# A change to a kernel

A Trainium2 kernel in raw Bass. Each change is traced through the code before it is run; then its result is given, and at the end why.

## The inputs

The reference program's inputs, by name, type and shape:

~~~text
L0_attn_x: float32 [2, 2048, 256]
L0_attn_means: float32 [8, 256]
L0_attn_prompt_weight: float32 [16, 256]
L0_attn_x_proj_weight: float32 [64, 256]
L0_attn_dt_projs_weight: float32 [256, 32]
L0_attn_dt_projs_bias: float32 [256]
L0_attn_A_logs: float32 [256, 16]
L0_attn_Ds: float32 [256]
L0_ffn_w_gate: float32 [256, 8]
L0_ffn_w1: float32 [8, 256, 512]
L0_ffn_w3: float32 [8, 256, 512]
L0_ffn_w2: float32 [8, 512, 256]
~~~

## The kernel

This version passes the check below. Parts that the changes do not touch are left out, as marked.

~~~python
from contextlib import ExitStack
import concourse.bass as bass
from concourse import mybir
F32 = mybir.dt.float32
U32 = mybir.dt.uint32
I32 = mybir.dt.int32
ALU = mybir.AluOpType
ACT = mybir.ActivationFunctionType
AX = mybir.AxisListType.X
P = 128
BATCH, LEN, D = 2, 2048, 256
TOK = BATCH * LEN
NT = TOK // P
KC = D // P
NB = 8
NS, DTR = 16, 32
NX = DTR + 2 * NS
E, H = 8, 512
HC = H // P
ROWW = D + 1
FT = (2 * TOK) // P + E - 1
FTP = FT + 1
CH = 512
NCH = TOK // CH
CPB = LEN // CH
TPC = CH // P
DG = 32
G = D // DG
NH = 4
RING = 4
SPI = G
SCAN_STEPS = (3, 4, 6, 7)
# ... lines 33 to 42 stand in the diff
    with ExitStack() as ctx:
        def sb(name, shape, dt=F32):
            return ctx.enter_context(nc.sbuf_tensor(name, shape, dt))
        def sem(name):
            return ctx.enter_context(nc.semaphore(name))
        def dram(name, shape):
            return nc.dram_tensor(name, shape, F32, kind="Internal").ap()
        xs_d = dram("xs_d", [TOK, D + 1])
# ... lines 51 to 57 stand in the diff
        dd = late[:, 0:2048].rearrange("p (s r c) -> p s r c", s=2, r=2)
        w1 = sb("w1", [P, E * KC * H])
        w3 = sb("w3", [P, E * KC * H])
        oh_b = [w3[:, h * GRP * 2 * FTP:(h + 1) * GRP * 2 * FTP].rearrange("p (t a j) -> p t a j", t=GRP, a=2)
                for h in range(HOT)]
        oh_a = [w3[:, 3456 + h * GRP * P:3456 + (h + 1) * GRP * P].rearrange("p (t j) -> p t j", t=GRP) for h in range(HOT)]
# ... lines 64 to 73 left out
        w2 = w2x[:, 0:E * HC * D]
# ... lines 75 to 78 left out
        idb = sb("idb", [P, TPC], U32)
        ids = sb("ids", [P, NT], U32)
        state = sb("state", [P, G * NH])
        keep = sb("keep", [P, NCH + 1])
# ... lines 83 to 97 stand in the diff
        flat = ring[:, :, :, :].rearrange("p a b c -> p (a b c)")
        def prep_buffers(v, el1, osort):
            return dict(xsr=v[:, 0:TPC * (D + 1)].rearrange("p (t c) -> p t c", c=D + 1),
                        xd=v[:, 2056:2056 + CH // 2], el=[v[:, 2568:3080], el1],
# ... lines 102 to 106 left out
        ut = [v.rearrange("p (k c) -> p k c", k=KC) for v in (pool[:, 1032:2056], flat[:, 1032:2056], flat[:, 6144:7168])]
# ... lines 108 to 119 left out
        def cut(n, parts=P):
            r = room[0] if room[0][1] + n <= room[0][2] else room[1]
            a = r[1]
            r[1] += n
            assert r[1] <= r[2]
            return r[0][0:parts, a:a + n]
# ... lines 126 to 132 stand in the diff
        lgT = cut(P)
        nat = cut(D * 3 + 64)
        stats = cut(2 * TPC * 6).rearrange("p (t c) -> p t c", c=6)
# ... lines 136 to 186 left out
        pd = fb[1]
        pt = ps("pt", 512)
        py = ps("py", 512)
        pz = py
        rows_ps = [(fa[0][:, :], fb[0][:, :]), (pb[:, 0:512], pb[:, 512:1024])]
# ... lines 192 to 210 stand in the diff
            eng.sem_inc(S["passed"], 1)
        def unit_index(chunk, g):
            return chunk * G + g
        def expert_turn(c, s):
            scans = len([m for m in SCAN_STEPS if m <= s])
            if isinstance(c, int) and c == 0:
                return s
            return c * (SPI + TPC) + (s + scans - TPC)
# ... lines 219 to 223 left out
        def landed(turn):
            return (turn + 2) * 16
        @block.sync
        def _(sp):
# ... lines 228 to 230 left out
            with sp.Fori(1, NCH // 2) as i:
                for h in range(2):
                    sp.wait_ge(x_sem[h], 16 * i)
                    apart(sp)
                    sp.dma_start(xin[:, bass.ds(8 * i + 4 * h, TPC), :],
# ... lines 236 to 242 stand in the diff
                sp.dma_start(acc_v[q], xin[:, TPC * q:TPC * q + TPC, :]).then_inc(S["acc_put"], 16)
            for e in range(E):
                load_up(e, w1, w1_in)
            sp.wait_ge(S["pad_ready"], 1)
            sp.dma_start(xn_d[TOK:TOK + P, :], pad).then_inc(S["xn_put"], 16)
            xn_v = xn_d[0:TOK, :].rearrange("(q j p) d -> q p j d", p=P, j=TPC)
            for q in range(NCH):
                sp.wait_ge(S[f"ln_rows{q % 2}"], TPC * (q // 2 + 1))
                sp.dma_start(xn_v[q], row[:, TPC * q:TPC * q + TPC, 0:D]).then_inc(S["xn_put"], 16)
            xs_v = xs_d.rearrange("(q j p) c -> q p j c", p=P, j=TPC)
            def load_sorted(c):
                sp.wait_ge(S[f"xs_put{c // CPB}"], 16 * NT // BATCH)
                if c >= 2:
# ... lines 256 to 264 stand in the diff
                    sp.dma_start(dd_d[D * c + P * h:D * c + P * h + P, :],
                                 prep[c % 2]["dd"][h].rearrange("p k c -> p (k c)")).then_inc(S[f"dd_put{c % 2}{h}"], 16)
            def store_bc(c):
                sp.wait_ge(S["pr_xd"], c + 1)
# ... lines 269 to 279 stand in the diff
                    apart(sp)
                    sp.wait_ge(S["du_put"], unit_index(c, g) - 1)
                apart(sp)
                for q in range(P // DG):
                    sp.dma_start(dd[DG * q:DG * q + DG, g % 2, :, :].rearrange("p k c -> p (k c)"),
                                 dd_d[bass.ds(unit_index(c, g) * DG, DG), :]).then_inc(dd_in[g % 2], 16)
            def load_bc(c, parity, quarters=range(P // DG)):
                for q in quarters:
                    for r in range(2):
                        n = r * NS + NH * q
                        src = bc_d[bass.ds(c, 1), n:n + NH, :].rearrange("o n c -> o (n c)").to_broadcast([DG, NH * CH])
                        sp.dma_start(bc[DG * q:DG * q + DG, parity, r, :, :] if isinstance(parity, int) else
                                     bc[DG * q:DG * q + DG, bass.ds(parity, 1), r, :, :], src).then_inc(S["bc_in"], 16)
            def load_down(e):
                sp.dma_start(w2[:, e * HC * D:(e + 1) * HC * D].rearrange("p (k d) -> p k d", k=HC),
                             w2_in[e].rearrange("(k p) d -> p k d", p=P)).then_inc(S["w2_in"], 16)
            load_sorted(0)
            sp.wait_ge(S["acc_put"], 16 * NCH)
            sp.wait_ge(S["ln_rows0"], NT // 2)
            sp.wait_ge(S["ln_rows1"], NT // 2)
            load_sorted(1)
# ... lines 301 to 327 stand in the diff
                    load_bc(0, 0, [c - 2])
                if c == 3:
                    for h in range(KC):
                        sp.wait_ge(S[f"dd_put0{h}"], 16)
                    load_dd(0, 0)
                    load_dd(0, 1)
            for n in range(KC * 2):
# ... lines 335 to 344 stand in the diff
                        load_dd(c, s)
                    if s == 3:
                        if not isinstance(c, int):
                            sp.wait_ge(S["hc_done"], G * c)
                            apart(sp)
                        sp.wait_ge(S["bc_in"], 128 * (c + 1))
# ... lines 351 to 375 stand in the diff
            po.memset(ident[:, :], 0.0).then_inc(S["pool_step"], 1)
            po.memset(fold[:, :], 0.0).then_inc(S["pool_step"], 1)
            po.memset(tri, 1.0).then_inc(S["pool_step"], 1)
            po.wait_ge(S["pool_step"], 3)
            po.affine_select(out=ident[:, :], in_=ident[:, :], compare_op=ALU.not_equal, fill=1.0, base=0,
                             pattern=[[-1, P]], channel_multiplier=1).then_inc(S["pool_const"], 1)
            for q in range(P // DG):
                po.affine_select(out=fold[:, :], in_=fold[:, :], compare_op=ALU.not_equal, fill=1.0, base=-DG * q,
                                 pattern=[[-1, DG]], channel_multiplier=1).then_inc(S["pool_step"], 1)
# ... lines 385 to 387 left out
            po.iota(row_u.bitcast(I32)[:, :, D:D + 1], [[P, NT], [0, 1]], base=0, channel_multiplier=1).then_inc(S["pool_const"], 1)
# ... lines 389 to 393 left out
            po.iota(c512, [[CH, NCH]], base=0, channel_multiplier=0, allow_small_or_imprecise_dtypes=True).then_inc(S["pool_const"], 1)
            po.iota(iota512[:, :], [[1, CH]], base=0, channel_multiplier=0, allow_small_or_imprecise_dtypes=True).then_inc(S["pool_const"], 1)
            def scatter(dst, index, t, done):
                po.indirect_dma_start(dst[:, :], bass.IndirectOffsetOnAxis(ap=index[:, t:t + 1], axis=0),
                                      row[:, t, 0:dst.shape[1]], None).then_inc(done, 16)
            for i in range(NCH // 2):
                po.wait_ge(S["ln_stats"], i + 1)
                for t in range(2 * TPC * i + TPC, 2 * TPC * (i + 1)):
                    po.tensor_scalar(row[:, t, 0:D], xin[:, t, :], mean[:, t:t + 1], rstd[:, t:t + 1], ALU.subtract,
                                     ALU.mult).then_inc(S["ln_rows1"], 1)
            po.wait_ge(S["ln_rows1"], NT // 2)
            po.wait_ge(S["pad_ready"], 1)
            po.dma_start(out[TOK:TOK + P, :], pad).then_inc(S["added"], 16)
            po.wait_ge(S["pos_ready"], 1)
            po.wait_ge(S["ln_rows0"], NT // 2)
# ... lines 409 to 434 stand in the diff
                    apart(po)
                po.wait_ge(S["added"], landed(turn - 1))
                apart(po)
                po.indirect_dma_start(out[:, :], bass.IndirectOffsetOnAxis(ap=meta.bitcast(U32)[:, slot, 0:1], axis=0),
                                      ye[:, parity, :], None, compute_op=ALU.add).then_inc(S["added"], 16)
            def add_scan(turn, c, n):
                po.wait_ge(S["yb_done"], c + 1)
                if not isinstance(c, int):
                    apart(po)
                po.wait_ge(S["added"], landed(turn - 1))
                apart(po)
                po.indirect_dma_start(out[:, :], bass.IndirectOffsetOnAxis(ap=idb[:, n:n + 1], axis=0), yb[:, n, :], None,
                                      compute_op=ALU.add).then_inc(S["added"], 16)
# ... lines 448 to 456 stand in the diff
                    for half in range(2):
                        states = slice(NH // 2 * half, NH // 2 * (half + 1))
                        c_rows = bc[:, 0, 1, states, :].rearrange("p n c -> p (n c)") if isinstance(c, int) else \
# ... lines 460 to 465 stand in the diff
            with po.Fori(1, NCH) as c:
# ... lines 467 to 474 stand in the diff
            po.wait_ge(S["added"], landed(REST_TURN + len(REST_ADDS) - 1))
        @block.scalar
        def _(ac):
            for group, name in ((((mnat, means_in), (pnat, prompt_in), (xpnat, xproj_in),
                                  (dtnat, dtw_in.rearrange("(k p) r -> p k r", p=P)),
# ... lines 480 to 486 stand in the diff
                for dst, src in group:
                    ac.dma_start(dst, src).then_inc(S[name], 16)
            ac.wait_ge(S["const_in"], 16 * CONST_LOADS)
# ... lines 490 to 492 left out
            ac.copy(xprojT[:, :, :].rearrange("p k c -> p (k c)"), pt[:, 0:128]).then_inc(S["small_cp"], 1)
            ac.copy(wg[:, :, 0:NB], pt[:, 128:144].rearrange("p (k r) -> p k r", k=KC)).then_inc(S["small_cp"], 1)
            ac.copy(mT, pt[:, 144:160].rearrange("p (k r) -> p k r", k=KC)).then_inc(S["small_cp"], 1)
            ac.copy(pT, pt[:, 160:192].rearrange("p (k r) -> p k r", k=KC)).then_inc(S["small_cp"], 1)
            for at in (0, NX):
                ac.copy(dtwT[at:at + DTR, :], pt[at:at + DTR, 192:448]).then_inc(S["small_cp"], 1)
            ac.wait_ge(S["ln_mm"], 2)
            ac.wait_ge(S["dve_const"], 1)
            ac.copy(cpT[:, DTR + NS:NX], py[0:NB, 0:NS]).then_inc(S["cp_ready"], 1)
# ... lines 502 to 505 left out
            for q in range(NCH):
# ... lines 507 to 509 left out
                for k, src in enumerate((fa[q % 2], fb[q % 2])):
                    ac.copy(xnT[:, q % 2, k, :], src[:, :]).then_inc(S["ln_ev"], 1)
# ... lines 512 to 514 left out
                ac.copy(lgT, pt[:, 0:P]).then_inc(S["ln_lgt"], 1)
            ac.wait_ge(S["sqrt_v"], 1)
            ac.activation(rn, var, ACT.Sqrt, scale=float(D)).then_inc(S["sqrt_done"], 1)
# ... lines 518 to 520 left out
            ac.wait_ge(S["const2_in"], 16 * CONST2_LOADS)
            ac.activation(aneg[:, :], aneg[:, :], ACT.Exp).then_inc(S["aneg_exp"], 1)
            def take_u(c):
                ac.wait_ge(S["pr_tr"], c + 1)
# ... lines 525 to 531 stand in the diff
                xd = prep[c % 2]["xd"]
                ac.wait_ge(S["pr_x"], c + 1)
# ... lines 534 to 537 left out
                ac.copy(xd, x_ps[c % 2]).then_inc(S["pr_xd"], 1)
# ... lines 539 to 554 left out
            def exps(c, g):
# ... lines 556 to 563 left out
                for n in range(NH):
                    ins = ac.activation(ring[:, g % RING, n, :], dd[:, g % 2, 0, :], ACT.Exp,
# ... lines 566 to 579 left out
            def hand_over(c):
                ac.wait_ge(S["ya_done"], G * (c + 1))
                ac.wait_ge(S["added"], landed(expert_turn(c, SCAN_STEPS[-1]) - 1))
                ac.copy(idb[:, :], ids[:, bass.ds(c * TPC, TPC)]).then_inc(S["idb_done"], 1)
                ac.wait_ge(S["idb_done"], c + 1)
                ac.copy(yb[:, :, :].rearrange("p t c -> p (t c)"), ya[:, :, :].rearrange("p t c -> p (t c)")).then_inc(S["yb_done"], 1)
            def take_sum(c, g):
                u = unit_index(c, g)
                ac.wait_ge(S["sum_done"], u + 1)
                if not (isinstance(c, int) and c == 0 and g == 0):
                    ac.wait_ge(S["ytr_done"], u)
                ac.copy(y1[:, :], pz[:, 256:384]).then_inc(S["y1_done"], 1)
            def weigh(g):
                ac.wait_ge(S["oh_b_done"], g + 1)
                for t in range(GRP):
                    at = GRP * g + t
# ... lines 596 to 607 stand in the diff
                softplus_abs(c)
                softplus_exp(c)
                if c + 1 < NCH:
# ... lines 611 to 619 stand in the diff
            def evac_ht(j):
                ac.wait_ge(S["htr_done"], j + 1)
                ac.copy(ht, pt[:, :]).then_inc(S["ht_done"], 1)
            def evac_y(j, parity, slot, turn):
                ac.wait_ge(S["w2_done"], j + 1)
                if turn is not None:
                    ac.wait_ge(S["added"], landed(turn))
                ac.activation(ye[:, parity, :], py[:, 0:D], ACT.Copy, scale=meta[:, slot, 1:2]).then_inc(S["ye_done"], 1)
# ... lines 628 to 641 left out
            def turn(c):
                exps(c, 0)
                for s in range(SPI):
                    j = SPI * c + 1 + s
                    tanh(j, (s + 1) % 2)
                    put_du(c, s)
# ... lines 648 to 654 stand in the diff
                        hand_over(c - 1)
                    evac_y(j - 1, s % 2, s, expert_turn(c, s - 2) if s >= 2 else
# ... lines 657 to 662 stand in the diff
            def turn_of(j):
                return REST_TURN + REST_ADDS.index(("expert", j)) if j >= SPI * NCH else expert_turn(NCH - 1, j - SPI * (NCH - 1))
            for j in REST:
                tanh(j, j % 2)
                evac_ht(j - 1)
                if j - REST[0] < 3:
# ... lines 669 to 675 stand in the diff
            evac_ht(FT - 1)
            evac_y(FT - 1, (FT - 1) % 2, (FT - 1) % SPI, turn_of(FT - 3))
        @block.vector
        def _(ve):
            chained = [0]
            def link(ins, base=0):
                chained[0] += 1
                ins.then_inc(S["chain"], 1)
                ve.wait_ge(S["chain"], base + chained[0])
            ve.memset(wg[:, :, 2 * NB:DG], 0.0)
            ve.memset(pad, 0.0).then_inc(S["pad_ready"], 1)
# ... lines 687 to 699 left out
            with ve.Fori(0, NCH // 2) as i:
                base = i * LN_LINKS
                q8 = 2 * TPC * i
                for h in range(2):
                    ve.wait_ge(x_sem[h], 16 * (i + 1))
                    for t in range(TPC * h, TPC * h + TPC):
                        ins = ve.bn_stats(stats[:, t, :], xin[:, bass.ds(q8 + t, 1), :].rearrange("p o d -> p (o d)"))
                link(ins, base)
                apart(ve)
                for t in range(2 * TPC):
                    ins = ve.bn_aggr(mv[:, t, :], stats[:, t, :])
# ... lines 711 to 713 left out
                ve.tensor_scalar(rt, mv[:, :, 1], EPS_LN, None, ALU.add).then_inc(S["ln_var"], 1)
                ve.wait_ge(S["ln_var"], i + 1)
                ve.wait_ge(S["ln_sd"], i + 1)
# ... lines 717 to 721 left out
                ve.tensor_copy(rstd[:, bass.ds(q8, 2 * TPC)], rs).then_inc(S["ln_stats"], 1)
                for t in range(TPC):
                    ve.tensor_scalar(row[:, bass.ds(q8 + t, 1), 0:D].rearrange("p o d -> p (o d)"),
                                     xin[:, bass.ds(q8 + t, 1), :].rearrange("p o d -> p (o d)"),
                                     mv[:, t, 0:1], rs[:, t:t + 1], ALU.subtract, ALU.mult).then_inc(S["ln_rows0"], 1)
            assert chained[0] - before_ln == LN_LINKS
            chained[0] = before_ln + LN_LINKS * (NCH // 2)
            ve.wait_ge(S["ln_rows0"], NT // 2)
# ... lines 730 to 738 stand in the diff
            def over_t(v):
                return v.rearrange("p (o k) -> p o k", o=1).to_broadcast([P, NT, NB])
            def first_largest(src, top, onehot):
                link(ve.tensor_reduce(top, src, AX, ALU.max))
                link(ve.tensor_tensor(eq, src, over_k(top), ALU.is_equal))
                link(ve.tensor_tensor(eq, eq, over_t(km8), ALU.mult))
# ... lines 745 to 758 left out
            half = NT * NB
# ... lines 760 to 824 left out
            def one_hots(g):
                at = GRP * g % NT
# ... lines 827 to 844 left out
                ve.tensor_copy(tab[:, :, 1], inv[:, 1, :]).then_inc(S["tab_ready"], 1)
# ... lines 846 to 909 left out
                ve.scalar_tensor_tensor(s, s, 1.0, fa[parity][:, :], ALU.add, ALU.mult).then_inc(S["s1_done"], 1)
                ve.wait_ge(S["s1_done"], j + 1)
                ve.wait_ge(S["b_done"], j + 1)
                ve.scalar_tensor_tensor(s, s, 0.5, fb[0][:, :], ALU.mult, ALU.mult).then_inc(S["silu_done"], 1)
# ... lines 914 to 925 left out
        def _(pe):
# ... lines 927 to 929 left out
            for k in range(KC):
# ... lines 931 to 935 left out
                for at in (0, NX):
                    ins = pe.matmul(pt[at:at + DTR, 192 + P * k:192 + P * k + P], dtnat[:, k, :], ident[:, :], start=True,
# ... lines 938 to 940 left out
            for k in range(KC):
                ins = pe.matmul(py[0:NB, 0:NS], mT[:, k, :], pT[:, k, :], start=(k == 0), stop=(k == KC - 1))
            ins.then_inc(S["ln_mm"], 2)
            pe.wait_ge(S["cp_ready"], 1)
            def turn_tokens(q):
# ... lines 946 to 948 left out
                for t in range(TPC):
                    pe.wait_ge(S[f"ln_rows{h}"], TPC * (q // 2) + t + 1)
                    for k, dst in enumerate((fa[h], fb[h])):
                        ins = pe.transpose(dst[:, P * t:P * t + P], row[:, TPC * q + t, P * k:P * k + P], ident[:, :])
# ... lines 953 to 957 left out
            for q in range(NCH):
# ... lines 959 to 963 left out
                for k in range(KC):
                    for t in range(TPC):
                        ins = pe.matmul(pt[DG * t:DG * t + DG, 0:P], wg[:, k, :], xnT[:, q % 2, k, P * t:P * t + P],
# ... lines 967 to 976 left out
            def turn_rows(c):
# ... lines 978 to 984 left out
                for t in range(TPC):
                    for k in range(KC):
                        ins = pe.transpose(rows_ps[c % 2][k][:, P * t:P * t + P], prep[c % 2]["xsr"][:, t, P * k:P * k + P],
                                           ident[:, :])
                ins.then_inc(S["pr_tr"], 1)
            def project(c):
# ... lines 991 to 996 left out
                for k in range(KC + 1):
                    lhs, rhs = (xprojT[:, k, :], ut[c % 3][:, k, :]) if k < KC else (cpT[:, :], buf["osort"])
                    for to, tokens in halves:
                        ins = pe.matmul(x_ps[c % 2][to, :], lhs, rhs[:, tokens], start=(k == 0), stop=(k == KC),
                                        tile_position=(0, to.start))
                ins.then_inc(S["pr_x"], 1)
            def project_delta(c):
                pe.wait_ge(S["pr_xd"], c + 1)
                for turn, done in ((0, "pr_dh"), (1, "pr_dp")):
                    for h in range(KC):
                        n = (h + turn) % 2
                        at = NX * n
                        if turn == 0 and c:
                            pe.wait_ge(S["pr_re"], KC * (c - 1) + h + 1)
                        if turn == 1:
                            pe.wait_ge(S[f"pr_dh{h}"], c + 1)
                        pe.matmul(delta_ps[h][:, CH // 2 * n:CH // 2 * n + CH // 2], dtwT[at:at + DTR, P * h:P * h + P],
                                  prep[c % 2]["xd"][at:at + DTR, :], start=True, stop=True,
# ... lines 1015 to 1031 stand in the diff
                pe.wait_ge(S["y1_done"], u + 1)
                if not (isinstance(c, int) and c == 0 and g == 0):
                    pe.wait_ge(S["ya_done"], u)
                pe.transpose(pz[:, 384:512], y1[:, :], ident[:, :]).then_inc(S["ytr_done"], 1)
            def invert(g):
                pe.wait_ge(S["oh_a_done"], g + 1)
                pe.wait_ge(S["oh_p_done"], g + 1)
                for t in range(GRP):
                    ins = pe.matmul(py[:, 0:2 * FTP], oh_a[g % HOT][:, t, :], oh_b[g % HOT][:, t, :, :].rearrange("p a j -> p (a j)"),
                                    start=(g == 0 and t == 0), stop=(g == NGRP - 1 and t == GRP - 1))
                ins.then_inc(S["inv_step"], 1)
# ... lines 1043 to 1045 left out
            invert(NGRP - 2)
            for c in range(NCH):
                project(c)
                if c == 0:
                    invert(NGRP - 1)
# ... lines 1051 to 1071 stand in the diff
                pe.wait_ge(S["silu_done"], j + 1)
# ... lines 1073 to 1092 stand in the diff
                elif not (isinstance(c, int) and c == 0):
                    turn_y(c - 1, k + G - 3)
                if k >= 2:
                    if not (isinstance(c, int) and c == NCH):
                        fold_states(c, k - 2)
                elif not (isinstance(c, int) and c == 0):
                    fold_states(c - 1, k + G - 2)
            def units_read(c, k):
                first = isinstance(c, int) and c == 0
                if not (first and k < 3):
                    pe.wait_ge(S["ya_done"], G * c + k - 2)
                if not (first and k < 2):
                    pe.wait_ge(S["y1_done"], min(G * NCH, G * c + k - 1) if isinstance(c, int) else G * c + k - 1)
            def turn(c):
# ... lines 1107 to 1130 stand in the diff
                if j - REST[0] < 3:
                    fold_units(NCH, j - REST[0])
                if j + 1 < FT:
                    after_scan = j - REST[0] >= 3
                    if after_scan:
# ... lines 1136 to 1150 stand in the diff
def kernel(**inputs):
    import numpy as _np
    import concourse.bacc as _bacc
# ... lines 1154 to 1168 left out
~~~

## The check

Each version is built for the chip and then run in the instruction-level simulator with its race detector on. The run must end, and the outputs must be finite and agree with the reference within bounds. A version can fail by a data race, a semaphore race, a deadlock, NaN or inf, wrong values, a read of memory that it has not written, or a refusal by the build. The simulator fills memory that was never written with NaN and refuses most reads of bytes that still belong to an earlier tile.

## Change 1, to the kernel above

~~~diff
--- before.py
+++ after.py
@@ -33,10 +33,11 @@
 REST_SCAN_STEPS = (1, 2, 3, 4)
 assert len(SCAN_STEPS) == TPC and SCAN_STEPS[-1] == SPI - 1
 REST = range(SPI * NCH + 1, FT)
-CONST_LOADS, CONST2_LOADS = 5, 6 + G
+CONST_LOADS, CONST2_LOADS = 5, 8
 GRP = 8
 NGRP = 2 * NT // GRP
 HOT = 3
+EARLY = 2
 EPS_LN, EPS_NORM = 1e-5, 1e-12
 BIG = 3.0e38
 def program(nc, x_in, means_in, prompt_in, xproj_in, dtw_in, dtb_in, alog_in, ds_in, gate_in, w1_in, w3_in, w2_in, out):
@@ -51,7 +52,6 @@
         xn_d = dram("xn_d", [TOK + P, D])
         bc_d = dram("bc_d", [NCH, 2 * NS, CH])
         dd_d = dram("dd_d", [NCH * D, 2 * CH])
-        u_d = dram("u_d", [NCH * D, CH])
         ring = sb("ring", [P, RING, NH, CH])
         bc = sb("bc", [P, 2, 2, NH, CH])
         late = sb("late", [P, 2 * 2 * CH + 2 * TPC * D])
@@ -83,15 +83,15 @@
         aneg = sb("aneg", [P, G * NH])
         ident = sb("ident", [P, P])
         fold = sb("fold", [P, DG])
-        skip = sb("skip", [DG, D])
+        skip = sb("skip", [P, D])
+        dcol = sb("dcol", [P, KC])
         y1 = sb("y1", [P, P])
         meta = sb("meta", [P, SPI, 2])
         tab = sb("tab", [P, FTP, 2])
         etab = sb("etab", [1, FTP], I32)
         pool = sb("pool", [P, 5128])
-        xr = [pool[:, at:at + D] for at in (0, 256, 3072, 3328)]
-        ug = pool[0:DG, 3584:4608].rearrange("p (s c) -> p s c", s=2)
-        xt = pool[:, 512:1024].rearrange("p (s c) -> p s c", s=2)
+        xr = pool[:, 0:512].rearrange("p (s c) -> p s c", s=2)
+        xt = [pool[:, at:at + D] for at in (512, 768, 3584, 3840)]
         sg = pool[:, 1024:2048].rearrange("p (s c) -> p s c", s=2)
         ht = pool[:, 2048:2560]
         ye = pool[:, 2560:3072].rearrange("p (s c) -> p s c", s=2)
@@ -126,7 +126,6 @@
         xnT = cut(2 * KC * CH).rearrange("p (s k c) -> p s k c", s=2, k=KC)
         lg = cut(NT * 16).rearrange("p (t c) -> p t c", c=16)
         pad = cut(D)
-        dcol = cut(G, DG)
         ones = cut(2 * NB * NT)
         tri = cut(P)
         wg = cut(KC * DG).rearrange("p (k c) -> p k c", k=KC)
@@ -192,19 +191,18 @@
         x_ps = [fa[1][:, 0:CH // 2], fa[1][:, CH // 2:CH]]
         inv = py[:, 0:2 * FTP].rearrange("p (a j) -> p a j", a=2)
         delta_ps = [fb[1], pt]
-        names = """passed x_in0 x_in1 const_in const2_in pad_ready xn_put w13_in w2_in ln_stats ln_var ln_sd ln_rows0 ln_rows1
+        names = """passed x_in0 x_in1 const_in const2_in pad_ready xn_put w1_in w3_in w2_in ln_stats ln_var ln_sd ln_rows0 ln_rows1
         ln_tr ln_ev ln_mm ln_lgt ln_back skip_ready acc_put pool_const dve_const small_tr small_cp cp_ready norm_sq
         norm_sqrt norm_ready sqrt_v sqrt_done chain masks_ready ranks_ready gap_ready exp_gap probs_ready pos_ready
         ffn_pos_ready pool_step xs_put0 xs_put1 oh_a_done oh_e_done oh_b_done oh_p_done inv_step tab_ready aneg_exp xs_in0 xs_in1 pr_tr pr_ut pr_os pr_x
         pr_xd pr_dp0 pr_dp1 pr_dh0 pr_dh1 pr_ab pr_ex pr_ln pr_de pr_du bc_put0 bc_put1 dd_put00 dd_put01 dd_put10
-        dd_put11 u_put0 u_put1 u_put2 ug_in0 ug_in1 pr_ids pr_re bc_in dd_in0 dd_in1 exp_done du_put dbu_done scan_done h_ready hc_done sum_done y1_done
-        ytr_done ya_done yb_done idb_done meta_in0 meta_in1 xr_in0 xr_in1 xr_in2 xr_in3 xtr_done xt_done a_done b_done tanh_done s1_done silu_done
+        dd_put11 pr_ids pr_re bc_in dd_in0 dd_in1 exp_done du_put dbu_done scan_done h_ready hc_done sum_done y1_done
+        ytr_done ya_done yb_done idb_done meta_in0 meta_in1 xr_in0 xr_in1 xtr_done xt_done a_done b_done tanh_done s1_done silu_done
         htr_done ht_done w2_done ye_done added""".split()
         S = {n: sem(n) for n in names}
         x_sem = [S["x_in0"], S["x_in1"]]
         dd_in = [S["dd_in0"], S["dd_in1"]]
-        xr_in = [S[f"xr_in{k}"] for k in range(4)]
-        ug_in = [S["ug_in0"], S["ug_in1"]]
+        xr_in = [S["xr_in0"], S["xr_in1"]]
         meta_in = [S["meta_in0"], S["meta_in1"]]
         block = ctx.enter_context(nc.Block())
         def apart(eng):
@@ -236,7 +234,7 @@
                                  x_v[bass.ds(2 * i + h, 1), :, :, :].rearrange("o p j d -> (o p) j d")).then_inc(x_sem[h], 16)
             def load_up(e, w, src):
                 sp.dma_start(w[:, e * KC * H:(e + 1) * KC * H].rearrange("p (k h) -> p k h", k=KC),
-                             src[e].rearrange("(k p) h -> p k h", p=P)).then_inc(S["w13_in"], 16)
+                             src[e].rearrange("(k p) h -> p k h", p=P)).then_inc(S["w1_in" if w is w1 else "w3_in"], 16)
             acc_v = out[0:TOK, :].rearrange("(q j p) d -> q p j d", p=P, j=TPC)
             for q in range(NCH):
                 sp.wait_ge(x_sem[q % 2], 16 * (q // 2 + 1))
@@ -256,9 +254,6 @@
                     sp.wait_ge(S["pr_tr"], c - 1)
                     sp.wait_ge(S["pr_ids"], c - 1)
                 sp.dma_start(prep[c % 2]["xsr"], xs_v[c]).then_inc(S[f"xs_in{c % 2}"], 16)
-            def store_u(c):
-                sp.wait_ge(S["pr_ut"], KC * (c + 1))
-                sp.dma_start(u_d[D * c:D * c + D, :].rearrange("(k p) t -> p k t", p=P), ut[c % 3]).then_inc(S[f"u_put{c % 3}"], 16)
             def store_dd(c):
                 for h in range(KC):
                     sp.wait_ge(S["pr_du"], KC * c + h + 1)
@@ -269,11 +264,6 @@
                 for n in range(2):
                     sp.dma_start(bc_d[c][:, CH // 2 * n:CH // 2 * n + CH // 2],
                                  prep[c % 2]["xd"][NX * n + DTR:NX * n + NX, :]).then_inc(S[f"bc_put{c % 2}"], 16)
-            def load_u(c, g):
-                if not (isinstance(c, int) and c == 0 and g < 2):
-                    sp.wait_ge(S["sum_done"], unit_index(c, g) - 1)
-                    apart(sp)
-                sp.dma_start(ug[:, g % 2, :], u_d[bass.ds(unit_index(c, g) * DG, DG), :]).then_inc(ug_in[g % 2], 16)
             def load_dd(c, g):
                 if not (isinstance(c, int) and c == 0 and g < 2):
                     sp.wait_ge(S["exp_done"], unit_index(c, g) - 1)
@@ -301,27 +291,26 @@
             def load_meta(j, slot, parity):
                 sp.dma_start(meta[:, slot, :], tab[:, bass.ds(j, 1), :].rearrange("p o c -> p (o c)")).then_inc(meta_in[parity], 16)
             load_sorted(2)
-            store_u(0)
             store_bc(0)
             for c in range(NCH):
                 if c + 3 < NCH:
                     load_sorted(c + 3)
                 if c + 1 < NCH:
-                    store_u(c + 1)
                     store_bc(c + 1)
                 store_dd(c)
-                if c == 0:
+                if c == NCH // 2 - 1:
+                    sp.wait_ge(S["tab_ready"], 1)
+                    for j in range(4):
+                        if j >= 2:
+                            sp.wait_ge(meta_in[j % 2], 16)
+                        load_meta(j, j, j % 2)
                     for h in range(2):
                         sp.wait_ge(S[f"xs_put{h}"], 16 * NT // BATCH)
                     sp.wait_ge(S["xn_put"], 16 * (NCH + 1))
                     sp.wait_ge(S["inv_step"], NGRP)
-                    sp.wait_ge(S["tab_ready"], 1)
-                    for j in range(5):
-                        if j >= 2:
-                            sp.wait_ge(meta_in[j % 2], 16 * (j // 2))
-                        load_meta(j, j, j % 2)
-                load_down(c)
-                load_up(c, w3, w3_in)
+                if NCH // 2 <= c < NCH // 2 + EARLY:
+                    load_up(c - NCH // 2, w3, w3_in)
+                    load_down(c - NCH // 2)
                 if c == 2:
                     sp.wait_ge(S["bc_put0"], 32)
                 if 2 <= c < 2 + P // DG:
@@ -335,10 +324,6 @@
                 sp.wait_ge(S[f"dd_put{n // 2}{n % 2}"], 16 * NCH // 2)
             for n in range(2):
                 sp.wait_ge(S[f"bc_put{n}"], 32 * NCH // 2)
-            for n in range(3):
-                sp.wait_ge(S[f"u_put{n}"], 16 * ((NCH - 1 - n) // 3 + 1))
-            load_u(0, 0)
-            load_u(0, 1)
             def turn(c):
                 for s in range(SPI):
                     if not (isinstance(c, int) and s < 2):
@@ -351,25 +336,26 @@
                         if not isinstance(c, int):
                             apart(sp)
                     j = SPI * c + 1 + s
-                    sp.wait_ge(S["xtr_done"], j + 2)
+                    sp.wait_ge(S["xtr_done"], j + 1)
                     if not isinstance(c, int):
                         apart(sp)
-                    sp.wait_ge(meta_in[(s + 1) % 2], 16 * (SPI // 2 * c + (s + 3) // 2 + 1))
+                    sp.wait_ge(meta_in[s % 2], 16 * (SPI // 2 * c + (s + 2) // 2 + 1))
                     if not isinstance(c, int):
                         apart(sp)
-                    load_meta(j + 4, (s + 5) % SPI, (s + 1) % 2)
-                    if not (isinstance(c, int) and s < 2):
-                        load_u(c, s)
+                    load_meta(j + 3, (s + 4) % SPI, s % 2)
                     if 3 <= s < 3 + P // DG:
                         load_bc((c + 1) % NCH, (c + 1) % 2, [s - 3])
+                    if isinstance(c, int) and s + EARLY < E:
+                        load_up(s + EARLY, w3, w3_in)
+                        load_down(s + EARLY)
             turn(0)
             with sp.Fori(1, NCH) as c:
                 turn(c)
             for j in REST:
-                if j + 4 < FT:
-                    sp.wait_ge(S["xtr_done"], j + 2)
-                    sp.wait_ge(meta_in[j % 2], 16 * ((j + 2) // 2 + 1))
-                    load_meta(j + 4, (j + 4) % SPI, j % 2)
+                if j + 3 < FT:
+                    sp.wait_ge(S["xtr_done"], j + 1)
+                    sp.wait_ge(meta_in[(j + 3) % 2], 16 * ((j + 1) // 2 + 1))
+                    load_meta(j + 3, (j + 3) % SPI, (j + 3) % 2)
             sp.wait_ge(S["bc_in"], 128 * (NCH + 1))
         @block.gpsimd
         def _(po):
@@ -409,26 +395,21 @@
             po.wait_ge(S["pool_const"], 3)
             for t in range(NT):
                 scatter(xs_d, pos_a, t, S[f"xs_put{t // (NT // BATCH)}"])
-            def gather(j, slot):
-                fixed = isinstance(j, int)
-                po.wait_ge(meta_in[slot % 2], 16 * (j // 2 + 1) if fixed else 8 * j + (16 if slot % 2 == 0 else 8))
-                if not fixed:
+            def gather(j, slot, parity):
+                po.wait_ge(meta_in[parity], 16 * (j // 2 + 1) if isinstance(j, int) else 8 * j + (16 if parity == 0 else 8))
+                if not isinstance(j, int):
                     apart(po)
-                if not fixed or j >= 4:
-                    po.wait_ge(S["xtr_done"], j - 3)
-                if not fixed:
+                if not isinstance(j, int) or j >= 2:
+                    po.wait_ge(S["xtr_done"], j - 1)
+                if not isinstance(j, int):
                     apart(po)
-                po.indirect_dma_start(xr[slot % 4], None, xn_d[:, :],
-                                      bass.IndirectOffsetOnAxis(ap=meta.bitcast(U32)[:, slot, 0:1], axis=0)).then_inc(xr_in[slot % 4], 16)
+                po.indirect_dma_start(xr[:, parity, :], None, xn_d[:, :],
+                                      bass.IndirectOffsetOnAxis(ap=meta.bitcast(U32)[:, slot, 0:1], axis=0)).then_inc(xr_in[parity], 16)
             po.wait_ge(S["xn_put"], 16 * (NCH + 1))
             po.wait_ge(S["pr_tr"], NCH - 1)
             po.wait_ge(S["pr_ids"], NCH - 1)
-            gather(0, 0)
-            gather(1, 1)
-            for h in range(KC):
-                po.wait_ge(S[f"dd_put0{h}"], 16 * NCH // 2)
-            gather(2, 2)
-            gather(3, 3)
+            for j in range(3):
+                gather(j, j, j % 2)
             def add_expert(turn, j, slot, parity):
                 po.wait_ge(S["ye_done"], j + 2)
                 if not isinstance(j, int):
@@ -448,9 +429,7 @@
             po.wait_ge(S["acc_put"], 16 * NCH)
             def turn(c):
                 for s in range(SPI):
-                    gather(SPI * c + 4 + s, (s + 4) % SPI)
-                    if s in SCAN_STEPS and not isinstance(c, int):
-                        add_scan(expert_turn(c, s) - 1, c - 1, SCAN_STEPS.index(s))
+                    gather(SPI * c + 3 + s, (s + 3) % SPI, (s + 1) % 2)
                     po.wait_ge(S["h_ready"], unit_index(c, s) + 1)
                     if not isinstance(c, int):
                         apart(po)
@@ -460,6 +439,8 @@
                             bc[:, bass.ds(c % 2, 1), 1, states, :].rearrange("p o n c -> p (o n c)")
                         r = ring[:, s % RING, states, :].rearrange("p n c -> p (n c)")
                         ins = po.tensor_tensor(r, r, c_rows, ALU.mult)
+                        if half == 0 and s in SCAN_STEPS and not isinstance(c, int):
+                            add_scan(expert_turn(c, s) - 1, c - 1, SCAN_STEPS.index(s))
                     ins.then_inc(S["hc_done"], 1)
                     add_expert(expert_turn(c, s), SPI * c + s, s, s % 2)
             turn(0)
@@ -467,8 +448,8 @@
                 turn(c)
             for i, (kind, n) in enumerate(REST_ADDS):
                 if kind == "expert":
-                    if n + 4 < FT:
-                        gather(n + 4, (n + 4) % SPI)
+                    if n + 3 < FT:
+                        gather(n + 3, (n + 3) % SPI, (n + 3) % 2)
                     add_expert(REST_TURN + i, n, n % SPI, n % 2)
                 else:
                     add_scan(REST_TURN + i, NCH - 1, n)
@@ -480,7 +461,7 @@
                                   (wg[:, :, NB:2 * NB], gate_in.rearrange("(k p) e -> p k e", p=P))), "const_in"),
                                 ((*((dtb[:, k:k + 1], dtb_in[P * k:P * k + P].rearrange("(p o) -> p o", o=1))
                                     for k in range(KC)),
-                                  *((dcol[:, g:g + 1], ds_in[DG * g:DG * g + DG].rearrange("(p o) -> p o", o=1)) for g in range(G)),
+                                  *((dcol[:, k:k + 1], ds_in[P * k:P * k + P].rearrange("(p o) -> p o", o=1)) for k in range(KC)),
                                   *((aneg[DG * q:DG * q + DG, :].rearrange("p (g n) -> p g n", g=G),
                                      alog_in.rearrange("(g d) (q n) -> q d g n", d=DG, n=NH)[q])
                                     for q in range(P // DG))), "const2_in")):
@@ -525,7 +506,6 @@
                 if c >= 3:
                     ac.wait_ge(S["pr_x"], c - 2)
                     ac.wait_ge(S["pr_du"], KC * (c - 2))
-                    ac.wait_ge(S[f"u_put{c % 3}"], 16 * (c // 3))
                 for k in range(KC):
                     ac.copy(ut[c % 3][:, k, :], rows_ps[c % 2][k]).then_inc(S["pr_ut"], 1)
             def take_x(c):
@@ -596,12 +576,11 @@
                     ins = ac.activation(oh_b[g % HOT][:, t, 1, :], oh_b[g % HOT][:, t, 1, :], ACT.Copy,
                                         scale=prf[:, at // NT, at % NT:at % NT + 1])
                 ins.then_inc(S["oh_p_done"], 1)
-            for g in range(NGRP - 2):
+            for g in range(NGRP - 1):
                 weigh(g)
             take_u(0)
-            weigh(NGRP - 2)
+            weigh(NGRP - 1)
             take_x(0)
-            weigh(NGRP - 1)
             for c in range(NCH):
                 if c + 1 < NCH:
                     take_u(c + 1)
@@ -611,9 +590,9 @@
                     take_x(c + 1)
                 softplus_ln(c)
             ac.wait_ge(S["aneg_exp"], 2)
-            def evac_xt(j, parity, bank=pt):
+            def evac_xt(j, slot, bank=pt):
                 ac.wait_ge(S["xtr_done"], j + 1)
-                ac.copy(xt[:, parity, :], bank[:, 0:D]).then_inc(S["xt_done"], 1)
+                ac.copy(xt[slot], bank[:, 0:D]).then_inc(S["xt_done"], 1)
             def tanh(j, parity):
                 ac.wait_ge(S["a_done"], j + 1)
                 ac.activation(sg[:, parity, :], fa[parity][:, :], ACT.Tanh, scale=0.5).then_inc(S["tanh_done"], 1)
@@ -648,7 +627,7 @@
                     evac_ht(j - 1)
                     take_units(c, s)
                     ac.wait_ge(S["b_done"], j)
-                    evac_xt(j + 1, s % 2)
+                    evac_xt(j + 1, (s + 2) % 4)
                     if s + 1 < SPI:
                         exps(c, s + 1)
                     if s == 2 and not isinstance(c, int):
@@ -657,6 +636,8 @@
                            None if isinstance(c, int) else expert_turn(c - 1, SPI - 1) - (1 - s))
             for n in range(2):
                 ac.wait_ge(S[f"bc_put{n}"], 32 * NCH // 2)
+            for h in range(KC):
+                ac.wait_ge(S[f"dd_put0{h}"], 16 * NCH // 2)
             turn(0)
             with ac.Fori(1, NCH) as c:
                 turn(c)
@@ -669,7 +650,7 @@
                     take_units(NCH, j - REST[0])
                 if j + 1 < FT:
                     ac.wait_ge(S["b_done"], j)
-                    evac_xt(j + 1, (j + 1) % 2, pd if j - REST[0] >= 3 else pt)
+                    evac_xt(j + 1, (j + 1) % 4, pd if j - REST[0] >= 3 else pt)
                 if j - REST[0] == 2:
                     hand_over(NCH - 1)
                 evac_y(j - 1, (j - 1) % 2, (j - 1) % SPI, turn_of(j - 3))
@@ -730,9 +711,8 @@
             ve.engine_nop().then_inc(S["sqrt_v"], 1)
             ve.wait_ge(S["const2_in"], 16 * CONST2_LOADS)
             ve.wait_ge(S["pool_const"], 1)
-            ve.tensor_tensor(skip[:, :].rearrange("p (g d) -> p g d", g=G),
-                             ident[0:DG, 0:DG].rearrange("p (o d) -> p o d", o=1).to_broadcast([DG, G, DG]),
-                             dcol.rearrange("p (g o) -> p g o", o=1).to_broadcast([DG, G, DG]), ALU.mult).then_inc(S["skip_ready"], 1)
+            for k in range(KC):
+                ve.tensor_scalar(skip[:, P * k:P * k + P], ident[:, :], dcol[:, k:k + 1], None, ALU.mult).then_inc(S["skip_ready"], 1)
             ve.wait_ge(S["ln_rows1"], NT // 2)
             def over_k(v):
                 return v.rearrange("p (t o) -> p t o", o=1).to_broadcast([P, NT, NB])
@@ -1015,17 +995,13 @@
                                   tile_position=(at, 0)).then_inc(S[f"{done}{h}"], 1)
             def fold_states(c, g):
                 u = unit_index(c, g)
-                pe.wait_ge(ug_in[g % 2], 16 * (c * (G // 2) + g // 2 + 1))
                 pe.wait_ge(S["hc_done"], u + 1)
                 if not (isinstance(c, int) and c == 0 and g == 0):
                     pe.wait_ge(S["y1_done"], u)
                 for n in range(NH):
                     for q in range(TPC):
-                        pe.matmul(pz[DG * q:DG * q + DG, 256:384], fold[:, :], ring[:, g % RING, n, P * q:P * q + P],
-                                  start=(n == 0), stop=False, tile_position=(0, DG * q))
-                for q in range(TPC):
-                    ins = pe.matmul(pz[DG * q:DG * q + DG, 256:384], skip[:, DG * g:DG * g + DG], ug[:, g % 2, P * q:P * q + P],
-                                    start=False, stop=True, tile_position=(0, DG * q))
+                        ins = pe.matmul(pz[DG * q:DG * q + DG, 256:384], fold[:, :], ring[:, g % RING, n, P * q:P * q + P],
+                                        start=(n == 0), stop=(n == NH - 1), tile_position=(0, DG * q))
                 ins.then_inc(S["sum_done"], 1)
             def turn_y(c, g):
                 u = unit_index(c, g)
@@ -1051,21 +1027,27 @@
                 if c < NCH - 1:
                     turn_rows(c + 1)
                 project_delta(c)
-            def turn_x(slot, landed, bank=pt):
-                pe.wait_ge(xr_in[slot], landed)
+            def turn_x(j, parity, landed, bank=pt):
+                pe.wait_ge(xr_in[parity], landed)
                 for k in range(KC):
-                    ins = pe.transpose(bank[:, P * k:P * k + P], xr[slot][:, P * k:P * k + P], ident[:, :])
+                    ins = pe.transpose(bank[:, P * k:P * k + P], xr[:, parity, P * k:P * k + P], ident[:, :])
                 ins.then_inc(S["xtr_done"], 1)
             def expert_of(j):
                 apart(pe)
                 return pe.value_load(etab[0:1, bass.ds(j, 1)], min_val=0, max_val=E - 1)
-            def up(j, parity, e):
+            def expert_landed(name, j, e):
+                if isinstance(j, int) and j <= SPI:
+                    pe.wait_ge(S[name], e * 16 + 16)
+                    apart(pe)
+            def up(j, parity, e, slot):
                 pe.wait_ge(S["xt_done"], j + 1)
                 for w, dst, done in ((w1, fa[parity], S["a_done"]), (w3, fb[0], S["b_done"])):
-                    if w is w3 and not (isinstance(j, int) and j == 0):
-                        pe.wait_ge(S["silu_done"], j)
+                    if w is w3:
+                        expert_landed("w3_in", j, e)
+                        if not (isinstance(j, int) and j == 0):
+                            pe.wait_ge(S["silu_done"], j)
                     for k in range(KC):
-                        ins = pe.matmul(dst[:, :], xt[:, parity, P * k:P * k + P],
+                        ins = pe.matmul(dst[:, :], xt[slot][:, P * k:P * k + P],
                                         w[:, bass.ds(e * (KC * H) + H * k, H)], start=(k == 0), stop=(k == KC - 1))
                     ins.then_inc(done, 1)
             def turn_h(j, parity):
@@ -1073,20 +1055,24 @@
                 for k in range(HC):
                     ins = pe.transpose(pt[:, P * k:P * k + P], sg[:, parity, P * k:P * k + P], ident[:, :])
                 ins.then_inc(S["htr_done"], 1)
-            def down(j, e):
+            def down(j, e, slot):
+                for k in range(KC):
+                    pe.matmul(py[:, P * k:P * k + P], xt[slot][:, P * k:P * k + P], skip[:, P * k:P * k + P], start=(k == 0),
+                              stop=False)
+                expert_landed("w2_in", j, e)
                 pe.wait_ge(S["ht_done"], j + 1)
                 for k in range(HC):
                     ins = pe.matmul(py[:, 0:D], ht[:, P * k:P * k + P],
-                                    w2[:, bass.ds(e * (HC * D) + D * k, D)], start=(k == 0), stop=(k == HC - 1))
+                                    w2[:, bass.ds(e * (HC * D) + D * k, D)], start=False, stop=(k == HC - 1))
                 ins.then_inc(S["w2_done"], 1)
             pe.wait_ge(S["pr_de"], KC * NCH)
             pe.wait_ge(S["pr_xd"], NCH)
-            pe.wait_ge(S["w13_in"], 16 * 2 * E)
+            pe.wait_ge(S["w1_in"], 16 * E)
+            pe.wait_ge(S["skip_ready"], KC)
             pe.wait_ge(S["tab_ready"], 1)
-            pe.wait_ge(S["skip_ready"], 1)
-            turn_x(0, 16)
-            up(0, 0, expert_of(0))
-            turn_x(1, 16)
+            turn_x(0, 0, 16)
+            up(0, 0, expert_of(0), 0)
+            turn_x(1, 1, 16)
             def fold_units(c, k):
                 if k >= 3:
                     turn_y(c, k - 3)
@@ -1107,24 +1093,24 @@
                 e_down, e_up = expert_of(SPI * c), expert_of(SPI * c + 1)
                 for s in range(SPI):
                     j = SPI * c + 1 + s
-                    up(j, (s + 1) % 2, e_up)
+                    up(j, (s + 1) % 2, e_up, (s + 1) % 4)
                     e_next = expert_of(j + 1) if s + 1 < SPI else None
                     turn_h(j - 1, s % 2)
                     pe.wait_ge(S["ye_done"], j)
                     fold_units(c, s)
                     pe.wait_ge(S["ht_done"], j)
-                    turn_x((s + 2) % 4, 16 * (SPI // 4 * c + (s + 2) // 4 + 1))
+                    turn_x(j + 1, s % 2, 16 * (SPI // 2 * c + (s + 2) // 2 + 1))
                     units_read(c, s)
-                    if isinstance(c, int) and s == 0:
-                        pe.wait_ge(S["w2_in"], 16 * E)
-                    down(j - 1, e_down)
+                    down(j - 1, e_down, s % 4)
                     e_down, e_up = e_up, e_next
             turn(0)
+            pe.wait_ge(S["w3_in"], 16 * E)
+            pe.wait_ge(S["w2_in"], 16 * E)
             with pe.Fori(1, NCH) as c:
                 turn(c)
             e_down, e_up = expert_of(REST[0] - 1), expert_of(REST[0])
             for j in REST:
-                up(j, j % 2, e_up)
+                up(j, j % 2, e_up, j % 4)
                 e_next = expert_of(j + 1) if j + 1 < FT else None
                 turn_h(j - 1, (j - 1) % 2)
                 pe.wait_ge(S["ye_done"], j)
@@ -1136,15 +1122,15 @@
                         pe.wait_ge(S["ya_done"], G * NCH)
                     else:
                         pe.wait_ge(S["ht_done"], j)
-                    turn_x((j + 1) % 4, 16 * ((j + 1) // 4 + 1), pd if after_scan else pt)
+                    turn_x(j + 1, (j + 1) % 2, 16 * ((j + 1) // 2 + 1), pd if after_scan else pt)
                 if j - REST[0] < 3:
                     units_read(NCH, j - REST[0])
-                down(j - 1, e_down)
+                down(j - 1, e_down, (j - 1) % 4)
                 e_down, e_up = e_up, e_next
             pe.wait_ge(S["ht_done"], FT - 1)
             turn_h(FT - 1, (FT - 1) % 2)
             pe.wait_ge(S["ye_done"], FT)
-            down(FT - 1, e_down)
+            down(FT - 1, e_down, (FT - 1) % 4)
 _INS = ["L0_attn_x", "L0_attn_means", "L0_attn_prompt_weight", "L0_attn_x_proj_weight", "L0_attn_dt_projs_weight",
         "L0_attn_dt_projs_bias", "L0_attn_A_logs", "L0_attn_Ds", "L0_ffn_w_gate", "L0_ffn_w1", "L0_ffn_w3", "L0_ffn_w2"]
 _OUTS = [((TOK + P, D), "float32")]
~~~

### Trace

1. Hunks in order.
- CONST2_LOADS becomes 8; EARLY = 2; `u_d` is dropped.
- `skip` becomes [P, D] and `dcol` a [P, KC] tensor. `xr` is two slots at pool 0:512, `xt` four slots at 512, 768, 3584, 3840, and `ug` goes.
- `w13_in` is split into `w1_in` and `w3_in`; `u_put*`, `ug_in*`, `xr_in2`, `xr_in3` go.
- SP: `store_u` and `load_u` go. Meta loads and the w3/w2 gating waits move to c == 3. w3/w2 of experts 0 and 1 load at c = 4, 5, and experts 2..7 in turn(0). Meta runs 3 ahead.
- Pool: gathers run 3 ahead on two slots; `add_scan` moves between the two half multiplies.
- ACT: the `weigh` order changes, `xt` slots change, and `dd_put0{h}` waits are added.
- DVE: `skip` is built as two diagonal blocks.
- PE: `fold_states` loses the skip term, `down` gains it in `py`, and `up`/`down` gain `expert_landed`.

2. Constants. The loads on `const2_in` are 2 `dtb`, 2 `dcol` and 4 `aneg`, which is 8. `skip_ready` rises twice, and PE waits `KC` = 2. Both match.

3. Meta counts.
- The first four loads put j = 0..3 on parities 0, 1, 0, 1, with a wait for 16 before j = 2 and j = 3.
- In turn(0), s = 0 loads tile 4 after `meta_in[0]` >= 32 (tiles 0 and 2). s = 7 loads tile 11 after `meta_in[1]` >= 80 (tiles 1, 3, 5, 7, 9).
- For REST j = 65, `16*((66)//2+1)` = 544, the 34 even tiles 0..66.
- Each parity therefore has only one load in flight.
- Is slot 3 overwritten by tile 11 too early? SP needs `xtr_done` >= 9. That transpose follows PE's `ye_done` >= 7, whose evacuations wait for the adds two tiles back, so tile 3's index has been consumed.

4. Gather counts.
- `gather(2, 2, 0)` waits `meta_in[0]` >= 32 and `xtr_done` >= 1, so slot 0 has been read.
- PE at s = 0 waits `xr_in[0]` >= 32; at s = 7 it waits `xr_in[1]` >= 80 for tile 9, the fifth odd one.
- A cycle? Pool turn s gathers tile s+3, needing tile s+1 transposed. PE did that one iteration earlier, with tile s+1 gathered two Pool turns before. SP's meta s+4 needs the same transpose. No loop appears.

5. `xt` slots. `xt[2]` and `xt[3]` lie in the pool range above 3072, which the old code entered only after the `dd_put0` waits. ACT now waits `S[f"dd_put0{h}"], 16 * NCH // 2` before turn(0), where `evac_xt(2, 2)` is the first write there. For reuse, `evac_xt(j+1)` overwrites tile j-3. It waits for the transpose of j+1, which PE issues after `down(j-2)`, hence after `down(j-3)`. The Trainium skill's tensor page says matmuls complete in program order, so that is closed.

6. PSUM in `down`. The k = 0 skip matmul writes `py[:, 0:128]` with start=True. k = 1 writes `py[:, 128:256]` with start=False. Does it add stale data? The skill's PSUM page says first_mm clears the bits over the whole 2 KiB bank in the quadrants written, so k = 1 overwrites, and the w2 matmuls accumulate on both. The shared `pz` columns 256:512 hold finished results, and clearing bits leaves their data. `units_read` precedes `down`, so the ACT reads of that bank are over. In `fold_states`, start at n == 0 acts per quadrant q.

7. Value of the skip term. `py` is scaled by `meta[:, slot, 1:2]`, so the token receives (p1 + p2)·x·Ds over its two slots. That equals the old term if the two weights sum to one; the lines forming them are left out.

8. `add_scan` between the halves touches `out`, `yb` and `idb`, not `ring`. `hand_over(c-1)` at ACT s = 2 depends on units of chunk c-1, not on Pool's unit 3, so the later position adds no cycle in printed lines. `weigh(NGRP-1)` now precedes `take_x(0)`; PE issues `invert(NGRP-2)` before `project(0)`. The DVE order around its last `one_hots` is left out.

9. w3 and w2 gating. SP waits `inv_step` >= NGRP, `xn_put` and `xs_put` at c == 3, before c = 4 overwrites `w3` and `w2x`. The one-hot overlay is therefore free.

10. Expert loads. SP issues `load_up(0, w3, …)` and `load_down(0)` at c = 4, then expert 1 at c = 5, then `load_up(s + EARLY, …)` at each s of turn(0) with `s + EARLY < E`. Every one increments the single semaphore `w3_in` (or `w2_in`) by 16. Could a load be needed before it is issued? Tile j = s+1 with all experts nonempty has e <= s+1, issued by SP step s-1 or earlier, so there is no hang.

11. The consumer is `pe.wait_ge(S[name], e * 16 + 16)`. With e = 0, `up(0, …)` waits `w3_in` >= 16. Does 16 mean that expert 0 landed? Between load 0 and load 1 SP waits for `pr_du` in `store_dd(5)` and similar things, but never for `w3_in`. Both loads can be in flight. The skill's DMA page states that completion is not FIFO on an issuing engine, and that with two DMAs sharing one semaphore the lower threshold can be met by the later one's increments. So, unless another wait orders them, expert 1's increments can satisfy the wait meant for expert 0.

12. Is there another line that closes it? `pe.wait_ge(S["w3_in"], 16 * E)` comes only after turn(0). Before the change PE waited for the full totals (`16 * 2 * E`, `16 * E`), where no partial count is trusted. The other partial DMA waits, such as `meta_in`, are held to one load in flight by an SP wait, as in step 3. In turn(0), SP's `xtr_done` and `meta_in` waits pace later loads, but `xtr_done` does not imply that every earlier w3 load landed. For tile 1, PE can need expert 0 or 1 while expert 2's load is in flight. The same holds for `w2_in`. None of these waits closes it.

13. Weighing. Slot, PSUM and meta rewrites close. The remaining fault is the per-expert threshold on shared DMA semaphores: a wait that different, unordered increments can meet. The first per-expert wait is at `up(0)`, on `w3_in` >= 16. The unordered weight read that follows would be the same fault seen as a data race. The forecast is a report of a semaphore race; a pass remains possible if the detector takes one queue's loads as ordered.

Verdict before the run: it fails with a semaphore race (chance of passing: 27 in 100).

### Result

The version passed the check. It also gave the right result on a Trainium2 chip.

## Why change 1 passed

A near version failed with a data race:

~~~text
PsumBankConflict: PSUM bank conflict (core 0): Activation READ(py) and the earlier PE WRITE(py) both use PSUM bank 7, partitions 0-31, and nothing orders them: the earlier instruction is PE instruction #428 and engine Activation is only synchronized with PE instructions through #426.
Prior Instruction I-4169 :  PE Matmult out=[dt.float32@py_set+128:[[512, 128], [1, 128]]] in=[dt.float32@skip_set+128:[[256, 128], [1, 128]], dt.float32@pool_set+640:[[5128, 128], [1, 128]]] start_tensor_calc=False stop_tensor_calc=False tile_size=(128, 128) tile_position=(0, 0) 
[cut]
~~~

From that version to this one (the hunks that bear on the fault; 6 others are left out):

~~~diff
--- before.py
+++ after.py
@@ -92,5 +92,5 @@
         pool = sb("pool", [P, 5128])
         xr = pool[:, 0:512].rearrange("p (s c) -> p s c", s=2)
-        xt = pool[:, 512:1024].rearrange("p (s c) -> p s c", s=2)
+        xt = [pool[:, at:at + D] for at in (512, 768, 3584, 3840)]
         sg = pool[:, 1024:2048].rearrange("p (s c) -> p s c", s=2)
         ht = pool[:, 2048:2560]
@@ -591,7 +591,7 @@
                 softplus_ln(c)
             ac.wait_ge(S["aneg_exp"], 2)
-            def evac_xt(j, parity, bank=pt):
+            def evac_xt(j, slot, bank=pt):
                 ac.wait_ge(S["xtr_done"], j + 1)
-                ac.copy(xt[:, parity, :], bank[:, 0:D]).then_inc(S["xt_done"], 1)
+                ac.copy(xt[slot], bank[:, 0:D]).then_inc(S["xt_done"], 1)
             def tanh(j, parity):
                 ac.wait_ge(S["a_done"], j + 1)
@@ -628,5 +628,5 @@
                     take_units(c, s)
                     ac.wait_ge(S["b_done"], j)
-                    evac_xt(j + 1, s % 2)
+                    evac_xt(j + 1, (s + 2) % 4)
                     if s + 1 < SPI:
                         exps(c, s + 1)
@@ -1054,9 +1056,8 @@
                     ins = pe.transpose(pt[:, P * k:P * k + P], sg[:, parity, P * k:P * k + P], ident[:, :])
                 ins.then_inc(S["htr_done"], 1)
-            def skip_rows(parity):
+            def down(j, e, slot):
                 for k in range(KC):
-                    pe.matmul(py[:, P * k:P * k + P], xt[:, parity, P * k:P * k + P], skip[:, P * k:P * k + P], start=(k == 0),
+                    pe.matmul(py[:, P * k:P * k + P], xt[slot][:, P * k:P * k + P], skip[:, P * k:P * k + P], start=(k == 0),
                               stop=False)
-            def down(j, e):
                 expert_landed("w2_in", j, e)
                 pe.wait_ge(S["ht_done"], j + 1)
@@ -1093,14 +1094,13 @@
                 for s in range(SPI):
                     j = SPI * c + 1 + s
-                    up(j, (s + 1) % 2, e_up)
+                    up(j, (s + 1) % 2, e_up, (s + 1) % 4)
                     e_next = expert_of(j + 1) if s + 1 < SPI else None
                     turn_h(j - 1, s % 2)
                     pe.wait_ge(S["ye_done"], j)
                     fold_units(c, s)
-                    skip_rows(s % 2)
                     pe.wait_ge(S["ht_done"], j)
                     turn_x(j + 1, s % 2, 16 * (SPI // 2 * c + (s + 2) // 2 + 1))
                     units_read(c, s)
-                    down(j - 1, e_down)
+                    down(j - 1, e_down, s % 4)
                     e_down, e_up = e_up, e_next
             turn(0)
@@ -1117,5 +1117,4 @@
                 if j - REST[0] < 3:
                     fold_units(NCH, j - REST[0])
-                skip_rows((j - 1) % 2)
                 if j + 1 < FT:
                     after_scan = j - REST[0] >= 3
@@ -1127,11 +1126,10 @@
                 if j - REST[0] < 3:
                     units_read(NCH, j - REST[0])
-                down(j - 1, e_down)
+                down(j - 1, e_down, (j - 1) % 4)
                 e_down, e_up = e_up, e_next
             pe.wait_ge(S["ht_done"], FT - 1)
             turn_h(FT - 1, (FT - 1) % 2)
             pe.wait_ge(S["ye_done"], FT)
-            skip_rows((FT - 1) % 2)
-            down(FT - 1, e_down)
+            down(FT - 1, e_down, (FT - 1) % 4)
 _INS = ["L0_attn_x", "L0_attn_means", "L0_attn_prompt_weight", "L0_attn_x_proj_weight", "L0_attn_dt_projs_weight",
         "L0_attn_dt_projs_bias", "L0_attn_A_logs", "L0_attn_Ds", "L0_ffn_w_gate", "L0_ffn_w1", "L0_ffn_w3", "L0_ffn_w2"]
~~~

The riskiest place is the skip term now accumulated in `py`. Since `pz = py`, its writes share PSUM bank 7 with the scan sums that ACT copies in `take_sum` and with the transposed `y1`. The Trainium skill's PSUM page makes the bank and quadrant the unit of collision, whatever the columns.

In the near version `skip_rows(s % 2)` stood right after `fold_units(c, s)` and before `units_read(c, s)`. The message names the k = 1 skip matmul (`py_set+128`, `skip_set+128`) as PE #428, against an Activation read of `py` ordered only through #426. That read is likely `take_sum`, released by `sum_done`.

Here the skip matmuls open `down`, after `units_read`, whose `y1_done` and `ya_done` waits cover those reads. At s = 2 of the first chunk, `y1_done` >= 1 covers unit 0; at s = 3, `ya_done` >= 1 covers its transpose.

The move makes `down(j - 1, ...)` read `xt` after `turn_x(j + 1, ...)` has released `evac_xt(j + 1, ...)`. With two slots that copy would overwrite tile j-1. With four it overwrites tile j-3, whose `down` precedes the transpose in PE order.

The trace in hindsight. Steps 11 to 13 went wrong as a forecast. They took `pe.wait_ge(S[name], e * 16 + 16)` with several loads in flight as something the detector would report. The hazard is the skill page's: two DMAs sharing one semaphore can meet the lower count early. That the checker models it was assumed. The printed code shows that one queue issues the loads in expert order and that the threshold is the cumulative count; the checker's rule is not printed. The passing version still has these lines. The checker reported nothing there.

Step 12 also says too much when it has an SP wait hold every other partial DMA wait to one load in flight. `sp.wait_ge(S[f"dd_put0{h}"], 16)` at c == 3 stands after `store_dd(0)` and `store_dd(2)` have both been issued on that semaphore, with no SP wait on it between them, and the gathers on `xr_in` are paced by Pool. Whether lines left out order the two stores is not shown.

Step 6 did close the real risk, in one sentence, without naming it as the riskiest place; step 13 only counts PSUM among the things that close.

Step 10 ends "so there is no hang" after assuming every expert nonempty. If tile 1 belonged to expert 3 or later, PE would wait for a load that SP issues only after `xtr_done` >= 3, beyond that `up`; not run.

To carry over. When a matmul term moves into a PSUM bank that other engines read, check that its first write, not only the group's last, stands after the waits for those reads, and that its operand's slot survives until the new place. Keep a skill-page hazard of the chip apart from a forecast of what the checker reports.
